# A change to a kernel

A Trainium2 kernel in raw Bass. Each change is traced through the code before it is run; then its result is given, and at the end why.

## The inputs

From the reference program:

~~~python
kernel_name = 'mk_seq_postln_d2_jaxref_r4_633cd6'
~~~

The reference program's inputs, by name, type and shape:

~~~text
L0_attn_x: float32 [4, 1024, 256]
L0_attn_A: float32 [16]
L0_attn_W_b: float32 [16, 256]
L0_attn_b_b: float32 [16]
L0_attn_W_c: float32 [256, 16]
L0_attn_b_c: float32 [256]
L0_attn_D: float32 [256]
L0_attn_W_t: float32 [1, 256]
L0_attn_b_t: float32 [1]
L0_attn_W_o: float32 [256, 256]
L0_attn_b_o: float32 [256]
L0_ffn_Wg: float32 [256, 8]
L0_ffn_W1: float32 [8, 256, 512]
L0_ffn_b1: float32 [8, 512]
L0_ffn_W2: float32 [8, 512, 256]
L0_ffn_b2: float32 [8, 256]
L1_attn_ln_w: float32 [256]
L1_attn_ln_b: float32 [256]
L1_attn_W_qkv: float32 [256, 768]
L1_attn_b_qkv: float32 [768]
L1_attn_W_proj: float32 [256, 256]
L1_attn_b_proj: float32 [256]
L1_ffn_w_gate: float32 [704, 256]
L1_ffn_w_up: float32 [704, 256]
L1_ffn_w_down: float32 [256, 704]
~~~

## The kernel

This version passes the check below. Parts that the changes do not touch are left out, as marked.

~~~python
from contextlib import ExitStack
import numpy as np
import concourse.bass as bass
from concourse import mybir
F32 = mybir.dt.float32
F32R = mybir.dt.float32r
U32 = mybir.dt.uint32
ALU = mybir.AluOpType
ACT = mybir.ActivationFunctionType
AX = mybir.AxisListType
P = 128
B, S, D = 4, 1024, 256
N = 16
TT = S // P
DC = D // P
HALF = 512
QW = HALF // 2
NH = S // HALF
E, HID = 8, 512
HC = HID // P
HEADS, DH = 16, 16
NP = HEADS // 2
NB = 4
CH = P // DH
KT = S // P
# ... lines 26 to 32 stand in the diff
IH = I // 2
BLK = 16
IC = (I + P - 1) // P
WP = 88
WT = I // WP
LN_EPS = 1e-5
STEP = float(2 ** 22 + 16)
BIG = 3.0e38
ST = 256
SA = ST // P
TILES = 2 * B * S // ST + E - 1
T2 = 2 * TT
# ... lines 45 to 48 left out
class Flow:
    def __init__(self, sem, per):
        self.sem, self.per, self.seen = sem, per, 0
    def inc(self, ins, times=1, by=1):
        ins.then_inc(self.sem, by)
        self.seen += times * by
    def wait(self, eng, b, n, ahead=0):
        eng.wait_ge(self.sem, b * self.per + (ahead * self.per + n))
class Count:
    def __init__(self, sem):
        self.sem, self.seen = sem, 0
    def inc(self, ins, by=1):
        ins.then_inc(self.sem, by)
        self.seen += by
    def wait(self, eng, n):
        eng.wait_ge(self.sem, n)
def transformer(nc, xT, state_cols, WtT, WbT, Wc4, WoT, Dv, bo, sel, Wg, W1, b1, W2, b2, rev,
                lnw_d, lnb_d, Wqkv, bqkv_d, Wproj, bproj, w_gate, w_up, w_down, ident_d, out):
    ctx = ExitStack()
    with ctx:
        def sb(name, shape, dt=F32):
            return ctx.enter_context(nc.sbuf_tensor(name, shape, dt))
# ... lines 71 to 87 left out
        X = sb("X", [P, TT, D])
# ... lines 89 to 123 left out
        upto = sb("upto", [P, E])
# ... lines 125 to 138 left out
        tab = sb("tab", [1, TILES], I32)
        b1t = sb("b1t", [P, TILES, HC])
        tmp1 = sb("tmp1", [P, TILES, HC])
        Qs = sb("Qs", [P, NB, S], F32R)
        Ks = sb("Ks", [P, NB, S], F32R)
        Qh = sb("Qh", [P, DC, S], F32R)
        Kh = sb("Kh", [P, DC, S], F32R)
        Ql1 = sb("Ql1", [P, S], F32R)
        Kl1 = sb("Kl1", [P, S], F32R)
        V = sb("V", [P, KT, HEADS, 32])
# ... lines 149 to 157 stand in the diff
        OTf = OT[:, :, :].rearrange("p g s -> p (g s)")
        Pf = [Pb[:, k, :, :].rearrange("p g n -> p (g n)") for k in range(2)]
        R2 = Vf[:, 0:TT * D].rearrange("p (t d) -> p t d", t=TT)
        Pbf = Pb[:, :, :, :].rearrange("p k g n -> p (k g n)")
        Qhf = Qh[:, :, :].rearrange("p c s -> p (c s)").bitcast(F32)
        Khf = Kh[:, :, :].rearrange("p c s -> p (c s)").bitcast(F32)
        xTb = [v[:, 2 * S * k:2 * S * (k + 1)].rearrange("p (c s) -> p c s", c=DC) for v in (OTf, Pbf) for k in range(2)]
        hh_sb = Kl1[:, :].bitcast(F32)
        aa = Vf[:, 3 * S:4 * S]
        bu = Vf[:, S:2 * S]
        Xa = [X[:, :, :], Qhf.rearrange("p (t d) -> p t d", t=TT)]
# ... lines 169 to 171 left out
        W1h, W1l = ([Qs[:, g + k, :].rearrange("p (c n) -> p c n", c=DC) for k in range(2)] for g in (0, 2))
        XTh, XTl = ([Ks[:, k, g * DC * ST:(g + 1) * DC * ST].rearrange("p (c n) -> p c n", c=DC) for k in range(2)] for g in range(2))
# ... lines 174 to 178 left out
        highhot = [entry(v[:, 0:2 * TT * COLS], COLS) for v in (
            Khf, XT[:, :, :].rearrange("p c s -> p (c s)"), X[:, :, :].rearrange("p t d -> p (t d)"), Qhf)]
        GT = XT[:, 0, 0:HALF].rearrange("p (c o n) -> p c o n", c=DC, o=DC)
# ... lines 182 to 187 left out
        OP = OTf.rearrange("p (u n) -> p u n", u=NP)
        Ql = [OT[:, 3, :], Ql1[:, :]]
        Kl = [OT[:, 2, :], Kl1[:, :]]
        ON = [Pb[:, k, 0, 0:D] for k in range(2)]
# ... lines 192 to 201 left out
        PS = ctx.enter_context(nc.psum_tensor("PS", [P, 8, HALF], F32))
# ... lines 203 to 206 left out
        s_const = sem("s_const")
        s_pro = sem("s_pro")
        s_proA = sem("s_proA")
        s_scan = sem("s_scan")
        s_proT = sem("s_proT")
        s_wq = sem("s_wq")
        s_wld = [sem(f"s_wld{w}") for w in range(3)]
        s_late = sem("s_late")
        s_wqn = sem("s_wqn")
        s_wtr = sem("s_wtr")
# ... lines 217 to 237 stand in the diff
            "l0", "ve", "rs", "nm", "xn", "lc", "rd", "df", "ee", "mk", "rk", "ah", "lw", "lh", "ix", "py", "mid0", "mid1",
            "tab", "b1", "w1a", "w1b", "w2a", "w2b", "xa", "xb", "xc", "b2a", "b2b", "wgs", "wgc", "gt", "gte", "gw", "hm", "ht", "hte", "hw",
# ... lines 240 to 251 stand in the diff
            before = [k for k in range(max(0, i - 8), i) if slot_bank(k) == slot_bank(i)]
            return before[-1] + 1 if before else 0
        halves = (range(0, TT // 2), range(TT // 2, TT))
        block = ctx.enter_context(nc.Block())
        wt_sb = Vf[:, 0:64].rearrange("p (c n) -> p c n", c=DC)
        wb_sb = Vf[:, 64:128].rearrange("p (c n) -> p c n", c=DC)
        wc_sb = Vf[:, 128:192].rearrange("p (c n) -> p c n", c=DC)
        wo_sb = Vf[:, 192:192 + 2 * D].rearrange("p (c n) -> p c n", c=DC)
        cols = sb("cols", [P, 7])
        bo_sb = sb("bo_sb", [1, D])
        sel_sb = sb("sel_sb", [1, 32])
        WN = [Khf[0:WP, :].rearrange("p (t k) -> p t k", t=WT),
              XT[:, :, :].rearrange("p c s -> p (c s)")[0:WP, :].rearrange("p (t k) -> p t k", t=WT),
              X[:, :, :].rearrange("p t d -> p (t d)")[:, 0:DC * I].rearrange("p (t k) -> p t k", t=DC)]
# ... lines 266 to 279 left out
        def _(sp):
            def load(dst, src, done=s_const):
                sp.dma_start(dst, src).then_inc(done, 16)
# ... lines 283 to 292 left out
            for b in range(B):
                sp.dma_start(xTb[b], xT.rearrange("(c p) s -> p c s", p=P)[:, :, b * S:(b + 1) * S]).then_inc(s_wq, 16)
# ... lines 295 to 302 left out
            def load_ffn(w, src):
                sp.dma_start(WN[w], src.rearrange("(t p) k -> p t k", p=WP if w < 2 else P)).then_inc(s_wld[w], 16)
            for b in range(B):
                sp.wait_ge(C["xn"].sem, TT * (b + 1))
                C[f"mid{b % 2}"].inc(sp.dma_start(x_mid[b * S:(b + 1) * S, :].rearrange("(t p) d -> p t d", p=P), Xa[b % 2]), by=16)
            sp.wait_ge(C["tab"].sem, 1)
            def load_w1(k):
                e = sp.value_load(tab[0:1, k:k + 1], min_val=0, max_val=E - 1)
                if k >= 2:
                    sp.wait_ge(C["wl"].sem, k - 1)
                C["w1a" if k % 2 == 0 else "w1b"].inc(sp.dma_start(
                    W1t[k % 2], W1[bass.ds(e, 1), :, :].rearrange("o (c p) n -> p (o c) n", p=P)), by=16)
                return e
            def load_w2(k, e):
                if k >= 2:
                    sp.wait_ge(C["yp"].sem, SA * (k - 1))
                if k == 0:
                    sp.wait_ge(C["ix"].sem, 2)
                C["w2a" if k % 2 == 0 else "w2b"].inc(sp.dma_start(
                    W2t[k % 2], W2[bass.ds(e, 1), :, :].rearrange("o (c p) n -> p (o c) n", p=P)), by=16)
                if k >= 2:
                    sp.wait_ge(C["ye"].sem, k - 1)
                C["b2a" if k % 2 == 0 else "b2b"].inc(sp.dma_start(
                    b2t[k % 2], b2[bass.ds(e, 1), :].to_broadcast([P, D])), by=16)
            def store_y(k):
                sp.wait_ge(C["ye"].sem, k + 1)
                C["sta" if k % 2 == 0 else "stb"].inc(sp.dma_start(
                    y_slot[k * ST:(k + 1) * ST, :].rearrange("(a p) d -> p a d", p=P), Ym[k % 2]), by=16)
            e_now = load_w1(0)
            for k in range(TILES):
# ... lines 333 to 338 left out
                if k in (1, 4, 7):
                    for q in range(2):
                        C[f"mid{q}"].wait(sp, 16 * B // 2)
# ... lines 342 to 344 left out
            sp.wait_ge(s_wev, len(turns))
            sp.wait_ge(s_one, 1)
            for k in range(NB):
                for a in range(2):
                    sp.dma_start(Ks[ROW * a + STACK:ROW * a + MROWS, k, :].bitcast(F32), ones[:, :]).then_inc(s_one, 16)
            for b in range(B):
                def stack(p):
                    k = p % NB
                    if p == NB:
                        F["qkv"].wait(sp, b, 8)
                    if p >= NB:
                        F["bp"].wait(sp, b, 2 * KT * (p - NB + 1))
                    for dst, high, parts in ((Qs, Qh, (0, 1, 0)), (Ks, Kh, (0, 0, 1))):
                        low = Ql if dst is Qs else Kl
                        if p == 0:
                            F["qkv"].wait(sp, b, 2 if dst is Qs else 4)
                        for a in range(1 if p == 0 and dst is Ks else 2):
                            h = 2 * p + a
                            c, r = h // CH, (h % CH) * DH
                            hi, lo = high[r:r + DH, c, :].bitcast(F32), low[c][r:r + DH, :].bitcast(F32)
# ... lines 365 to 388 stand in the diff
            pool.wait_ge(C["lw"].sem, 1)
            for b in range(2):
                for k in range(2):
                    for t in range(TT):
                        ins = pool.tensor_scalar(lowhot[b][:, k * TT + t, :], lane[:, :], low[:, b, k, t:t + 1],
                                                 token[:, b * TT + t:b * TT + t + 1], ALU.is_equal, ALU.mult)
            C["lh"].inc(ins)
            for q in range(2):
                C[f"mid{q}"].wait(pool, 16 * B // 2)
            pool.wait_ge(C["ix"].sem, 2)
            for k in range(TILES):
                if k >= 3:
                    pool.wait_ge(C["tp"].sem, k - 2)
                for a in range(SA):
                    C[("xa", "xb", "xc")[k % 3]].inc(pool.indirect_dma_start(
                        Xm[k % 3][:, a, :], None, x_mid[:, :], bass.IndirectOffsetOnAxis(idx[:, SA * k + a:SA * k + a + 1], 0)), by=16)
            pool.wait_ge(C["sta"].sem, 16 * ((TILES + 1) // 2))
            pool.wait_ge(C["stb"].sem, 16 * (TILES // 2))
            pool.wait_ge(C["py"].sem, 1)
            def fetch(b):
                F["xin"].inc(pool.dma_start(
                    Xin, x_mid.rearrange("(n p) d -> p n d", p=P)[:, bass.ds(b * TT, TT), :]), by=16)
                F["cp"].inc(pool.tensor_copy(posb[:, :, :], posy[:, bass.ds(b, 1), :, :].rearrange("p o k t -> p (o k) t")))
                F["svc"].inc(pool.tensor_copy(svb[:, :, :], sv[:, bass.ds(b, 1), :, :].rearrange("p o k t -> p (o k) t")))
            def gathers(groups):
                for g in groups:
                    for t in (2 * g, 2 * g + 1):
                        for k, dst in enumerate((Y1, Y2)):
                            F[f"gat{g}"].inc(pool.indirect_dma_start(
                                dst[:, t, :], None, y_slot[:, :], bass.IndirectOffsetOnAxis(posb[:, k, t:t + 1], 0)), by=16)
            def residual(b, ahead):
                F["xw"].wait(pool, b, TT, ahead)
                F["xn"].inc(pool.tensor_copy(X[:, :, :], XN))
            def first_keys(b, ahead):
                F["qkv"].wait(pool, b, 4, ahead)
                for row, part in enumerate((Kh[DH:2 * DH, 0, :].bitcast(F32), Kh[DH:2 * DH, 0, :].bitcast(F32), Kl[0][DH:2 * DH, :].bitcast(F32))):
                    at = ROW + row * DH
                    F["kst"].inc(pool.dma_start(Ks[at:at + DH, 0, :].bitcast(F32), part), by=16)
# ... lines 427 to 429 left out
            def sequence(b, more):
                if more:
                    F["vv"].wait(pool, b, TT)
                    F[f"stk{NB - 1}"].wait(pool, b, NP // NB * STK)
                    fetch(b + 1)
                    F["cp"].wait(pool, b, 1, 1)
                    for g in range(TT // 2):
                        F["pv"].wait(pool, b, PVS * (APART * g + 5 * KT - 4))
# ... lines 438 to 442 left out
                for k in range(2):
                    F["xr"].wait(pool, b, k + 1)
                    F["px"].inc(pool.tensor_tensor(blocks(xq[k]), X[:, 4 + 2 * k:6 + 2 * k, :].rearrange("p t (k w) -> p (t k) w", w=BLK),
# ... lines 446 to 455 left out
                if more:
# ... lines 457 to 459 left out
                    F["stk0"].wait(pool, b, STK - KST, 1)
                F["xa"].wait(pool, b, TT - 2 + TT // 2)
                F["xd"].wait(pool, b, 2 + TT // 2)
                F["outd"].inc(pool.dma_start(out.rearrange("(n p) d -> p n d", p=P)[:, bass.ds(b * TT, TT), :], OB), by=16)
# ... lines 464 to 476 left out
            pool.wait_ge(s_one, 1 + 16 * 2 * NB)
        @block.scalar
        def _(act):
# ... lines 480 to 482 left out
            C["gte"].inc(act.activation(XT[:, 0, 0:HALF], PS[:, 4, :], ACT.Copy))
            act.wait_ge(s_proT, 1)
            C["hm"].inc(act.activation(Hm, PS[:, 7, 0:D], ACT.Copy))
            act.wait_ge(s_proT, 2)
            act.wait_ge(s_pro, 2)
            act.activation(aa.rearrange('p (h n) -> p h n', h=NH), PS[:, 0:2, :], ACT.Exp, scale=-1.0, bias=cols[:, 6:7]).then_inc(s_proA, 1)
            act.activation(bu.rearrange('p (h n) -> p h n', h=NH), PS[:, 2:4, :], ACT.Identity, bias=cols[:, 2:3]).then_inc(s_proA, 1)
            act.wait_ge(C["ht"].sem, 1)
            C["hte"].inc(act.activation(XT[:, 1, 0:D], PS[:, 6, 0:D], ACT.Copy))
            act.wait_ge(C["gw"].sem, 1)
            C["gw"].inc(act.activation(Gm[:, :, D:DW], PS[:, 5, E:E + DC * E].rearrange("p (c e) -> p c e", c=DC), ACT.Copy))
            act.wait_ge(C["hw"].sem, 1)
            for b in range(B):
                ins = act.activation(Hz[32 * b:32 * b + 32, b, D:DW], PS[32 * b:32 * b + 32, 5, 4 * E:5 * E], ACT.Copy)
            C["hw"].inc(ins)
            act.wait_ge(s_scan, 1)
            act.activation(aa[:, :], aa[:, :], ACT.Exp, scale=cols[:, 0:1]).then_inc(s_proA, 1)
            def normalise(h):
# ... lines 501 to 504 left out
                C["rs"].inc(act.activation(y0[:, 0, 0:4], lnv[:, 0, 0:4], ACT.Exp, scale=-0.5))
# ... lines 506 to 508 left out
                for t in range(4):
                    C["xn"].inc(act.activation(Xa[q][:, 4 * (h % 2) + t, :], PS[:, 4 * (h % 2) + t, 0:D], ACT.Identity,
                                               scale=rsA[:, 4 * (h % 4) + t:4 * (h % 4) + t + 1],
                                               bias=nmA[:, 4 * (h % 4) + t:4 * (h % 4) + t + 1]))
            for h in range(2 * B):
                normalise(h)
                if h in (4, 7):
                    act.wait_ge(C["df"].sem, 1 + h // 7)
                    C["ee"].inc(act.activation(r1[:, 5, :], r1[:, 4, :], ACT.Exp))
            act.wait_ge(s_late, N_LATE)
            def x_turned(k):
# ... lines 520 to 522 left out
                C["te"].inc(act.activation(XTh[k % 2], PS[:, 0, :].rearrange("p (c n) -> p c n", c=DC), ACT.Copy))
            def first_high(k):
# ... lines 525 to 527 left out
                C["wh"].inc(act.activation(W1h[k % 2], W1t[k % 2], ACT.Copy))
# ... lines 529 to 532 left out
            for k in range(TILES):
# ... lines 534 to 543 left out
                if k in w_tile:
                    n = w_tile.index(k)
                    _, dst, rows, width = turns[n]
                    act.wait_ge(s_wtr, n + 1)
                    act.activation(dst, PS[0:rows, 1, 0:width], ACT.Copy).then_inc(s_wev, 1)
            def ahead_root(b, ahead):
# ... lines 550 to 552 left out
                F["rs"].inc(act.activation(y0[:, :, :], lnv[:, :, :], ACT.Exp, scale=-0.5))
            def next_rows(b, ahead, rows):
                F["nm"].wait(act, b, 1, ahead)
                for t in rows:
                    F["zn"].inc(act.activation(ZN[:, t, :], R[:, t, :], ACT.Identity, scale=rstd[:, 1, t:t + 1], bias=nmr[:, 1, t:t + 1]))
            def next_residual(rows):
                for t in rows:
                    F["xw"].inc(act.activation(XN[:, t, :], R[:, t, :], ACT.Identity, scale=rstd[:, 0, t:t + 1], bias=nmr[:, 0, t:t + 1]))
            def turned(b, ahead):
                for u in range(4):
                    c, th = u // 2, u % 2
                    F["trp"].wait(act, b, u + 1, ahead)
                    F["xt"].inc(act.activation(XT[:, c, th * HALF:(th + 1) * HALF], PS[:, u, :], ACT.Identity,
                                               scale=lnw[:, c:c + 1], bias=lnb[:, c:c + 1]))
            def qk_evac(b, ahead, units):
                for u in units:
                    F["qkp"].wait(act, b, u + 1, ahead)
                    c, w, th = u // 4, (u % 4) // 2, u % 2
                    dst = (Kh if w else Qh)[:, c, th * HALF:(th + 1) * HALF]
                    F["qka"].inc(act.activation(dst, PS[:, u % 4, :], ACT.Identity,
                                                bias=bqkv[:, w * DC + c:w * DC + c + 1]))
            def sequence(b, more):
                def evac_o(p):
                    F["pv"].wait(act, b, 2 * KT * (p + 1))
                    F["ov"].inc(act.activation(OP[:, p, :], PS[:, 7, :], ACT.Copy))
                def late_root(i):
                    F["vel"].wait(act, b, i + 1)
                    F["rsl"].inc(act.activation(ll[:, :], vl[:, :], ACT.Ln))
                    F["rsl"].wait(act, b, 2 * i + 1)
                    F["rsl"].inc(act.activation(yl[:, :], ll[:, :], ACT.Exp, scale=-0.5))
                def late_rows(i, rows):
                    F["nml"].wait(act, b, i + 1)
                    for t in rows:
                        F["xa"].inc(act.activation((OB if i else X)[:, t, :], R2[:, t, :], ACT.Identity, scale=rl[:, t:t + 1], bias=nl[:, t:t + 1]))
                qk_evac(b, 0, range(4, 8))
                for t in range(TT):
                    F["vp"].wait(act, b, t + 1)
                    if t == TT // 2:
# ... lines 591 to 607 stand in the diff
                for n in range(TT):
                    F["mp"].wait(act, b, n + 1)
                    for c in range(DC):
                        ins = act.activation(MT[:, c, n * P:(n + 1) * P], PS[:, 4 + n % 2, c * P:(c + 1) * P],
                                             ACT.Identity, bias=bqkv[:, 2 * DC + c:2 * DC + c + 1])
                    F["mt"].inc(ins)
                late_root(0)
                late_rows(0, range(2, TT))
                for k in range(2):
                    F["trp"].wait(act, b, 4 + k + 1)
                    w = 2 - k
                    for t in range(2 * k, 2 * k + w):
                        ins = act.activation(XT[:, :, t * P:(t + 1) * P],
                                             PS[:, 4 + k, t % 2 * D:(t % 2 + 1) * D].rearrange("p (c n) -> p c n", c=DC), ACT.Copy)
# ... lines 622 to 633 left out
                for t in range(TT):
# ... lines 635 to 642 left out
                    if t + 3 < TT:
                        n = t + 3
                        F["xl"].inc(act.activation(XT[:, :, n * P:(n + 1) * P],
                                                   PS[:, 5, D:2 * D].rearrange("p (c n) -> p c n", c=DC), ACT.Copy))
                    if t:
                        F["dp"].wait(act, b, t)
                    act.activation(HT[:, 0:4, :], PS[:, 4, :].rearrange("p (c n) -> p c n", c=4), ACT.Copy)
                    act.activation(HT[:, 4, :], PS[:, 5, 0:P], ACT.Copy)
                    F["htv"].inc(act.activation(HT[0:I - 5 * P, 5, :], PS[0:I - 5 * P, 5, P:2 * P], ACT.Copy))
# ... lines 652 to 672 left out
        def _(pe):
# ... lines 674 to 688 left out
            for m, w in enumerate((wt_sb, wb_sb)):
                for h in range(NH):
                    for c in range(DC):
                        for b in range(B):
                            ins = pe.matmul(PS[32 * b:32 * b + 32, 2 * m + h, :], w[:, c, :],
                                            xTb[b][:, c, h * HALF:(h + 1) * HALF], start=(c == 0), stop=(c == DC - 1),
                                            skip_group_check=True)
# ... lines 696 to 725 left out
            def warm(n, bank):
                for _ in range(n):
                    ins = pe.matmul(PS[:, bank, :], ident[:, :], wqkv[:, 0, 0:HALF], start=True, stop=True)
# ... lines 729 to 782 left out
            for k in range(TILES):
# ... lines 784 to 788 left out
                if k in w_tile:
# ... lines 790 to 793 left out
                    for p0, p1, at, src, w in turns[n][0]:
                        ins = pe.transpose(PS[p0:p1, 1, at:at + w], src, ident[0:w, 0:w])
                    ins.then_inc(s_wtr, 1)
            second_layer(TILES - 1)
            pe.wait_ge(s_one, 1 + 16 * 2 * NB)
# ... lines 799 to 807 left out
            def qk_unit(b, ahead, u):
                c, w, th = u // 4, (u % 4) // 2, u % 2
                if u >= 4:
                    F["qkv"].wait(pe, b, u - 3, ahead)
                for kc in range(DC):
                    if w:
                        tokens = XT[:, kc, th * HALF:(th + 1) * HALF].rearrange("p (i q) -> p i q", q=P)
# ... lines 815 to 820 left out
                F["qkp"].inc(ins)
            def sequence(b, more):
                for u in range(4, 8):
                    qk_unit(b, 0, u)
                def values(t):
                    same = [k for k in range(t) if value_bank(k) == value_bank(t)]
                    if same:
                        F["vv"].wait(pe, b, same[-1] + 1)
                    for kc in range(DC):
                        ins = pe.matmul(PS[:, value_bank(t), 0:D], XT[:, kc, t * P:(t + 1) * P], wqkv[:, kc, 2 * D:3 * D],
# ... lines 831 to 837 stand in the diff
                    if n == 0:
                        F["kst"].wait(pe, b, KST)
                    i = unit_slot(n)
                    if slot_free(i):
                        F["sld"].wait(pe, b, slot_free(i))
# ... lines 843 to 857 stand in the diff
                        if n >= 2 * UN + LATER and n % UN == LATER:
# ... lines 859 to 932 stand in the diff
                        F["on"].wait(pe, b, 2 * i - 2)
                    for p in range(NP):
                        ins = pe.transpose(PS[:, 2 * (i % 2) + p // 4, p % 4 * P:(p % 4 + 1) * P],
                                           OP[:, p, i * P:(i + 1) * P], ident[:, :])
                    F["op"].inc(ins)
                def project(n):
                    F["mt"].wait(pe, b, n + 1)
                    if n >= 2:
                        F["rr"].wait(pe, b, n - 1)
                    o = PS[:, 6 + n % 2, 0:D]
# ... lines 943 to 958 left out
                for _ in range(36):
                    pe.matmul(PS[:, 3, 0:P], ident[:, :], ident[:, :], start=True, stop=True)
                XQv = XQ.rearrange("p (t d) -> p t d", t=TT)
                def x_tile_turn(t, bank, at):
# ... lines 963 to 966 left out
                    for c in range(DC):
                        ins = pe.transpose(PS[:, bank, at + c * P:at + (c + 1) * P], XQv[:, t, c * P:(c + 1) * P], ident[:, :])
# ... lines 969 to 995 left out
                for t in range(TT):
                    if t + 1 < TT:
                        gate_up(t + 1)
                    elif more:
# ... lines 1000 to 1009 left out
                    elif t + 2 < TT:
# ... lines 1011 to 1031 left out
        def _(dve):
# ... lines 1033 to 1062 left out
            pro(dve.tensor_reduce(token[:, 0:1], below[:, :], AX.X, ALU.add))
# ... lines 1064 to 1093 left out
            def choose(g):
                dve.wait_ge(C["lc"].sem, 4 * (g + 1))
                for k in range(2):
                    L = a(0) if k == 0 else a(3)
                    pro(dve.tensor_reduce(one(k), L, AX.X, ALU.max))
                    pro(dve.tensor_tensor(a(1), L, bc(k), ALU.is_equal))
                    pro(dve.tensor_tensor(a(1), a(1), rv, ALU.mult))
                    pro(dve.tensor_reduce(one(2 + k), a(1), AX.X, ALU.max))
# ... lines 1102 to 1108 left out
            def place(g):
# ... lines 1110 to 1117 left out
                bb = slice(2 * g, 2 * g + 2)
                for k in range(2):
                    pro(dve.tensor_copy(which[:, bb, k, :], one(2 + k).rearrange("p (b t) -> p b t", t=TT)))
                    pro(dve.tensor_reduce(posr[:, bb, k, :], pick[:, k, :, :].rearrange("p (b t) e -> p b t e", t=TT), AX.X, ALU.add))
# ... lines 1122 to 1127 left out
            def weights(g):
                dve.wait_ge(C["ee"].sem, g + 1)
                bb = slice(2 * g, 2 * g + 2)
# ... lines 1131 to 1165 left out
            pro(dve.tensor_reduce(tiles_of[:, :], full[:, :, :], AX.X, ALU.add))
            pro(dve.tensor_tensor_scan(upto[:, :], ones_sq[:, 0:E], tiles_of[:, :], 0.0, ALU.mult, ALU.add))
            pro(dve.tensor_tensor(shift[:, :], upto[:, :], tiles_of[:, :], ALU.subtract))
# ... lines 1169 to 1175 left out
            pro(dve.tensor_reduce(flat(which), wide, AX.X, ALU.add))
# ... lines 1177 to 1179 left out
            dve.sem_inc(C["py"].sem, 1)
# ... lines 1181 to 1183 left out
            pro(dve.tensor_tensor(past[:, :, :], ke(upto[:, :]), kk, ALU.is_le))
            pro(dve.tensor_reduce(tv[:, :], past[:, :, 0:E - 1], AX.X, ALU.add))
# ... lines 1186 to 1204 left out
            def quant(src, parts, n, dst, xn, m):
# ... lines 1206 to 1208 left out
                yield dve.tensor_reduce(qmx[0:parts, 0:nb], v3(src), AX.X, ALU.max, apply_absolute_value=True)
# ... lines 1210 to 1218 left out
            def weight_quant():
                for w in range(3):
# ... lines 1221 to 1223 left out
                    for h in range(2):
                        sl = flat[:, h * n // 2:(h + 1) * n // 2]
                        for ins in quant(sl, parts, n // 2, sl, WQ1[0:parts, 0:n // 2], WQ2[0:parts, 0:n // 2]):
# ... lines 1227 to 1256 left out
            def row_statistics(src, rows, link):
                for t in rows:
                    ins = dve.bn_stats(st[:, t, :], src[:, t, :])
                link(ins)
                for t in rows:
                    ins = dve.bn_aggr(mv[:, t, :], st[:, t, :])
                link(ins)
            def combine(b, ahead, link, rows):
                F["svc"].wait(dve, b, 1, ahead)
                F["xin"].wait(dve, b, 16, ahead)
                for t in rows:
                    F[f"gat{t // 2}"].wait(dve, b, 64, ahead)
                    F["y1"].inc(dve.scalar_tensor_tensor(R[:, t, :], Y1[:, t, :], svb[:, 0, t:t + 1], Xin[:, t, :], ALU.mult, ALU.add))
                for t in rows:
                    F["y1"].wait(dve, b, t + 1, ahead)
                    F["y2"].inc(dve.scalar_tensor_tensor(R[:, t, :], Y2[:, t, :], svb[:, 1, t:t + 1], R[:, t, :], ALU.mult, ALU.add))
                F["y2"].wait(dve, b, rows[-1] + 1, ahead)
                row_statistics(R, rows, link)
            def linked(b, flow, count, ahead=0):
                def link(ins):
                    count[0] += 1
                    F[flow].inc(ins)
                    F[flow].wait(dve, b, count[0], ahead)
                return link
            def ahead_variance(link):
                link(dve.tensor_scalar(ve[:, 1, :], mv[:, :, 1], 1.0 + LN_EPS, LN_EPS * LN_EPS, ALU.mult, ALU.add))
                F["ve"].inc(dve.tensor_scalar(ve[:, 0, :], mv[:, :, 1], LN_EPS, None, ALU.add))
            def ahead_norm(b, ahead, link):
                F["rs"].wait(dve, b, 2, ahead)
                link(dve.tensor_tensor(yt[:, :, :], y0[:, :, :], y0[:, :, :], ALU.mult))
                link(dve.tensor_tensor(yt[:, :, :], yt[:, :, :], ve[:, :, :], ALU.mult))
                link(dve.tensor_scalar(yt[:, :, :], yt[:, :, :], -0.5, 1.5, ALU.mult, ALU.add))
                link(dve.tensor_tensor(rstd[:, :, :], yt[:, :, :], y0[:, :, :], ALU.mult))
                F["nm"].inc(dve.scalar_tensor_tensor(nmr[:, :, :], mv[:, :, 0].unsqueeze(1).to_broadcast([P, 2, TT]), -1.0,
                                                     rstd[:, :, :], ALU.mult, ALU.mult))
            def qk_low(b, ahead, units):
                for u in units:
                    c, w, th = u // 4, (u % 4) // 2, u % 2
                    F["qka"].wait(dve, b, u + 1, ahead)
                    hi, lo = ((Kh, Kl) if w else (Qh, Ql))
                    sl = slice(th * HALF, (th + 1) * HALF)
                    F["qkv"].inc(dve.scalar_tensor_tensor(lo[c][:, sl], PS[:, u % 4, :], bqkv[:, w * DC + c:w * DC + c + 1],
                                                          hi[:, c, sl].bitcast(F32), ALU.add, ALU.subtract))
                    F["qkv"].wait(dve, b, u + 1, ahead)
            def sequence(b, more):
                links = [0]
                link = linked(b, "chain", links)
                steps = [0]
                step = linked(b, "ahead", steps, 1)
# ... lines 1306 to 1308 left out
                def late_norm(i, last, own, ahead_units=((), ())):
                    link(last)
                    for t in range(TT):
                        ins = dve.bn_aggr(mvl[:, t, :], stl[:, t, :])
                    link(ins)
# ... lines 1314 to 1317 left out
                        F["xa"].wait(dve, b, TT - 2)
                    link(dve.tensor_tensor(tl[:, :], yl[:, :], yl[:, :], ALU.mult))
                    link(dve.tensor_tensor(tl[:, :], tl[:, :], vl[:, :], ALU.mult))
                    link(dve.tensor_scalar(tl[:, :], tl[:, :], -0.5, 1.5, ALU.mult, ALU.add))
                    link(dve.tensor_tensor(rl[:, :], tl[:, :], yl[:, :], ALU.mult))
                    F["nml"].inc(dve.scalar_tensor_tensor(nl[:, :], mvl[:, :, 0], -1.0, rl[:, :], ALU.mult, ALU.mult))
                    qk_low(b, 1, ahead_units[1])
                    for t in range(own):
                        F["xd"].inc(dve.tensor_scalar((OB if i else X)[:, t, :], R2[:, t, :], mvl[:, t, 0:1], rl[:, t:t + 1],
                                                      ALU.subtract, ALU.mult))
# ... lines 1328 to 1358 stand in the diff
                F["x2"].inc(ins)
                if more:
                    for g in range(TT // 2):
                        combine(b, 1, step, (2 * g, 2 * g + 1))
                    ahead_variance(step)
                def proj_add(n):
                    F["pr"].wait(dve, b, n + 1)
                    if n == 0:
                        F["x2"].wait(dve, b, 1)
                    F["rr"].inc(dve.tensor_tensor(R2[:, n, :], PS[:, 6 + n % 2, 0:D], X[:, n, :], ALU.add))
                def ffn_add(t):
                    F["dp"].wait(dve, b, t + 1)
                    F["dr"].inc(dve.tensor_tensor(R2[:, t, :], PS[:, 6 + t % 2, 0:D], X[:, t, :], ALU.add))
                for n in range(TT):
                    i, qh = n // 2, n % 2
# ... lines 1374 to 1377 left out
                    link(dve.reciprocal(rc[:, qh, :], heads[:, :, qh, DH]))
                    if n >= 2:
                        F["mp"].wait(dve, b, n - 1)
                    F["on"].inc(dve.tensor_tensor(ON[n % 2].rearrange("p (h d) -> p h d", d=DH), heads[:, :, qh, 0:DH],
                                                  rc[:, qh, :].unsqueeze(2).to_broadcast([P, HEADS, DH]), ALU.mult))
# ... lines 1383 to 1391 left out
                Xf = X[:, :, :].rearrange("p t d -> p (t d)")
                w = 2 * D
                def quant_x(g):
# ... lines 1395 to 1399 left out
                    sl_g = slice(g * w, (g + 1) * w)
                    for q, ins in enumerate(quant(Xf[:, sl_g], P, w, XQ[:, sl_g], XW[:, 0:w], XQ[:, sl_g])):
                        if q < 9:
                            link(ins)
                        else:
                            F["xq"].inc(ins)
                def scales_x(g):
                    F["xa"].wait(dve, b, 2 * g)
                    nb = w // BLK
                    sl_b = slice(g * nb, (g + 1) * nb)
                    link(dve.tensor_reduce(qmx[:, sl_b], Xf[:, g * w:(g + 1) * w].rearrange("p (k w) -> p k w", w=BLK), AX.X, ALU.max,
                                           apply_absolute_value=True))
                    link(dve.tensor_scalar(qsc[:, sl_b], qmx[:, sl_b], 1.0 / 6.0, 1e-12, ALU.mult, ALU.max))
                    link(dve.tensor_scalar(qmx[:, sl_b], qsc[:, sl_b], 1.0 + 2.0 ** -22, None, ALU.mult))
# ... lines 1414 to 1418 left out
                for t in range(TT):
# ... lines 1420 to 1427 left out
                    for q, ins in enumerate(quant(Hb, P, I, HQ, qn_h, qm_h)):
                        if q < 9:
                            link(ins)
# ... lines 1431 to 1434 left out
                    if more and t == 2:
                        ahead_norm(b, 1, step)
# ... lines 1437 to 1444 left out
                assert links[0] == CHAIN, links
                assert not more or steps[0] == AHEAD, steps
            first = [0]
            step = linked(0, "ahead", first)
            for g in range(TT // 2):
                combine(0, 0, step, (2 * g, 2 * g + 1))
            ahead_variance(step)
            ahead_norm(0, 0, step)
# ... lines 1453 to 1460 left out
def kernel(L0_attn_x, L0_attn_A, L0_attn_W_b, L0_attn_b_b, L0_attn_W_c, L0_attn_b_c, L0_attn_D, L0_attn_W_t,
# ... lines 1462 to 1471 left out
    arrays = dict(
        xT=f(L0_attn_x).reshape(B * S, D).T,
        state_cols=np.stack([pad(L0_attn_A), pad(L0_attn_b_t), pad(L0_attn_b_b), first], 1),
# ... lines 1475 to 1505 left out
~~~

## The check

Each version is built for the chip and then run in the instruction-level simulator with its race detector on. The run must end, and the outputs must be finite and agree with the reference within bounds. A version can fail by a data race, a semaphore race, a deadlock, NaN or inf, wrong values, a read of memory that it has not written, or a refusal by the build. The simulator fills memory that was never written with NaN and refuses most reads of bytes that still belong to an earlier tile.

## Change 1, to the kernel above

~~~diff
--- before.py
+++ after.py
@@ -26,7 +26,7 @@
 STACK = 3 * DH
 MROWS = STACK + 2
 ROW = 64
-LEAD, START = 12, 6
+LEAD, START = 12, 8
 APART, PVS = 4, 2
 SOON, LATER = 1, 4
 I = 704
@@ -149,9 +149,9 @@
         Pb = sb("Pb", [P, 2, 4, HALF])
         OT = sb("OT", [P, 4, S])
         MX = sb("MX", [P, 2, 2, TT, 2])
-        NM = sb("NM", [P, 2, TT])
-        NMs = sb("NMs", [P, 2, 2, TT], F32R)
-        MR = sb("MR", [4 * TT, 2, P], F32R)
+        NM = sb("NM", [P, 2, TT // 2])
+        NMs = sb("NMs", [P, 2, 2, TT // 2], F32R)
+        MR = sb("MR", [2 * TT, 2, P], F32R)
         ones = sb("ones", [2, S])
         rc = sb("rc", [P, 2, HEADS])
         Vf = V[:, :, :, :].rearrange("p k h c -> p (k h c)")
@@ -217,21 +217,23 @@
         s_wev = sem("s_wev")
         s_one = sem("s_one")
         s_room = sem("s_room")
-        UN = 2 * TT * 2
-        SLOTS = NP * UN + NP
+        UN = 2 * TT
+        NU = 2 * NP
+        QT = TT // 2
+        SLOTS = NU * UN + NU
         STK, KST = 16 * 12, 16 * 3
         flows = dict(
             **{f"gat{g}": 16 * 4 for g in range(4)}, xin=16, cp=1, svc=1, y1=TT, y2=TT,
             ve=1, rs=2, nm=1, vel=2, rsl=4, nml=2, zn=TT, xn=1, xw=TT, xa=TT - 2 + TT // 2, xd=2 + TT // 2, x2=1, vm=1, trp=4 + 2, xt=4 + 2, xl=TT - 3,
-            qkp=8, qka=8, qkv=8, vp=TT, vv=TT, **{f"stk{k}": NP // NB * STK - (0 if k else KST) for k in range(NB)}, kst=KST, mrow=16 * 2 * NP,
-            slp=SLOTS, sld=SLOTS, nms=NP,
+            qkp=8, qka=8, qkv=8, vp=TT, vv=TT, **{f"stk{k}": NP // NB * STK - (0 if k else KST) for k in range(NB)}, kst=KST, mrow0=16 * 2 * NU // 2, mrow1=16 * 2 * NU // 2,
+            slp=SLOTS, sld=SLOTS, nms=NU,
             bp=2 * KT * NP, ex=2 * KT * NP, pv=2 * KT * NP, ov=NP,
             op=TT // 2, on=TT, mp=TT, mt=TT, pr=TT, rr=TT,
             xq=2, xr=2, px=8, xm=2, xp=2, gup=TT, sg=TT, hh=TT, hq=TT, htp=TT, htv=TT, dp=TT, dr=TT,
             outd=16, ahead=0, chain=0,
         )
         F = {k: Flow(sem("f_" + k), v) for k, v in flows.items()}
-        CHAIN, AHEAD = 132, 13
+        CHAIN, AHEAD = 148, 13
         F["ahead"].per = AHEAD
         F["chain"].per = CHAIN
         C = {k: Count(sem("c_" + k)) for k in (
@@ -240,12 +242,14 @@
             "tp", "te", "tl", "wh", "wl", "hp", "hr", "yp", "ye", "sta", "stb")}
         def unit_slot(n):
             return n + (1 + max(0, n - UN - LATER) // UN if n >= UN + SOON else 0)
-        def turn_slot(p):
-            if p + 1 == NP:
+        def turn_slot(u):
+            if u + 1 == NU:
                 return SLOTS - 1
-            return UN * (p + 1) + (LATER if p else SOON) + p
+            return UN * (u + 1) + (LATER if u else SOON) + u
         def slot_bank(i):
             return (4, 5, 6, 0, 1, 2)[i % 6] if i < UN else 4 + (i - UN) % 3
+        def weights_of(n):
+            return Pb[:, n // 2 % 2, 2 * (n % 2):2 * (n % 2) + 2, :]
         def value_bank(t):
             return (7, 3)[t % 2]
         def slot_free(i):
@@ -365,24 +369,28 @@
                             for row, part in enumerate(parts):
                                 at = ROW * a + row * DH
                                 F[f"stk{k}"].inc(sp.dma_start(dst[at:at + DH, k, :].bitcast(F32), lo if part else hi), by=16)
-                def maxima_row(p):
-                    F["sld"].wait(sp, b, turn_slot(p) + 1)
+                def maxima_row(u):
+                    p, qh = u // 2, u % 2
+                    F["sld"].wait(sp, b, turn_slot(u) + 1)
                     if p >= NB:
                         F["bp"].wait(sp, b, 2 * KT * (p - NB + 1))
                     for a in range(2):
-                        r, at = ROW * a + STACK, 2 * a * TT
-                        F["mrow"].inc(sp.dma_start(
-                            Qs[r:r + 2, p % NB, :].rearrange("o (t q) -> o t q", t=TT).bitcast(F32),
-                            MR[at:at + 2 * TT, p % 2, :].bitcast(F32)), by=16)
-                for p in range(NB - 1):
+                        r, at = ROW * a + STACK, 2 * a * QT
+                        F[f"mrow{qh}"].inc(sp.dma_start(
+                            Qs[r:r + 2, p % NB, qh * HALF:(qh + 1) * HALF].rearrange("o (t q) -> o t q", t=QT).bitcast(F32),
+                            MR[at:at + 2 * QT, u % 2, :].bitcast(F32)), by=16)
+                stack(0)
+                stack(1)
+                maxima_row(0)
+                for p in range(2, NB):
                     stack(p)
-                maxima_row(0)
-                stack(NB - 1)
+                    maxima_row(p - 1)
                 for p in range(NB, NP):
-                    maxima_row(p - NB + 1)
+                    for u in range(2 * (p - NB) + NB - 1, 2 * (p - NB) + NB + 1):
+                        maxima_row(u)
                     stack(p)
-                for p in range(NP - NB + 1, NP):
-                    maxima_row(p)
+                for u in range(2 * (NP - NB) + NB - 1, NU):
+                    maxima_row(u)
         @block.gpsimd
         def _(pool):
             pool.memset(ones[:, :], 1.0).then_inc(s_one, 1)
@@ -591,17 +599,13 @@
                         F["xn"].wait(act, b, 1)
                     F["vv"].inc(act.activation(V[:, t, :, 0:DH], PS[:, value_bank(t), 0:D].rearrange("p (h d) -> p h d", d=DH),
                                                ACT.Copy))
-                for p in range(NP):
-                    for kt in range(KT):
-                        for qh in range(2):
-                            n = 2 * (KT * p + kt) + qh
-                            F["bp"].wait(act, b, n + 1)
-                            if n >= 4:
-                                F["pv"].wait(act, b, n - 3)
-                            F["ex"].inc(act.activation(Pb[:, kt % 2, 2 * qh:2 * qh + 2, :],
-                                                       PS[:, 2 * qh:2 * qh + 2, :], ACT.Exp, scale=0.25))
-                            if kt == 0 and p > 0 and qh == 0:
-                                evac_o(p - 1)
+                for n in range(NU * KT):
+                    F["bp"].wait(act, b, n + 1)
+                    if n >= 4:
+                        F["pv"].wait(act, b, n - 3)
+                    F["ex"].inc(act.activation(weights_of(n), PS[:, 2 * (n % 2):2 * (n % 2) + 2, :], ACT.Exp, scale=0.25))
+                    if n > 2 and n % (2 * KT) == 1:
+                        evac_o(n // (2 * KT) - 1)
                 evac_o(NP - 1)
                 if more:
                     ahead_root(b, 1)
@@ -831,7 +835,7 @@
                                         start=(kc == 0), stop=(kc == DC - 1))
                     F["vp"].inc(ins)
                 def score_max(n):
-                    p, r = n // UN, n % UN
+                    p, r = n // (2 * UN), n % (2 * UN)
                     t, kh, a = r // 4, r % 4 // 2, r % 2
                     if r == 0:
                         F[f"stk{p % NB}"].wait(pe, b, (p // NB + 1) * STK - (0 if p % NB else KST))
@@ -843,15 +847,15 @@
                     rows = slice(ROW * a, ROW * a + STACK)
                     F["slp"].inc(pe.matmul(PS[:, slot_bank(i), :], Qs[rows, p % NB, t * P:(t + 1) * P],
                                            Ks[rows, p % NB, kh * HALF:(kh + 1) * HALF], start=True, stop=True))
-                def turn_max(p):
-                    i = turn_slot(p)
-                    F["nms"].wait(pe, b, p + 1)
+                def turn_max(u):
+                    i = turn_slot(u)
+                    F["nms"].wait(pe, b, u + 1)
                     F["sld"].wait(pe, b, slot_free(i))
-                    F["slp"].inc(pe.transpose(PS[0:4 * TT, slot_bank(i), 0:P],
+                    F["slp"].inc(pe.transpose(PS[0:2 * TT, slot_bank(i), 0:P],
                                               NMs[:, :, :, :].rearrange("p a k t -> p (a k t)").bitcast(F32), ident[:, :]))
                 issued = [0]
                 def maxima(upto):
-                    while issued[0] < min(upto, NP * UN):
+                    while issued[0] < min(upto, NU * UN):
                         n = issued[0]
                         if n == UN + SOON:
                             turn_max(0)
@@ -859,74 +863,70 @@
                             turn_max(n // UN - 1)
                         score_max(n)
                         issued[0] += 1
-                def transposed_scores(p, kt, qh):
-                    n = 2 * (KT * p + kt) + qh
+                def transposed_scores(n):
+                    u, kt = n // KT, n % KT
+                    p, qh = u // 2, u % 2
+                    if kt == 0:
+                        F[f"mrow{qh}"].wait(pe, b, 16 * 2 * (p + 1))
                     if n >= 2:
                         F["ex"].wait(pe, b, n - 1)
                     for a in (1, 0):
                         rows = slice(ROW * a, ROW * a + MROWS)
-                        ins = pe.matmul(PS[:, 2 * qh + a, :], Ks[rows, p % NB, kt * P:(kt + 1) * P],
+                        ins = pe.matmul(PS[:, 2 * (n % 2) + a, :], Ks[rows, p % NB, kt * P:(kt + 1) * P],
                                         Qs[rows, p % NB, qh * HALF:(qh + 1) * HALF], start=True, stop=True)
                     F["bp"].inc(ins)
-                def weigh(m, qh):
-                    p, kt = m // KT, m % KT
-                    if kt == 0 and p:
+                def weigh(n):
+                    u, kt = n // KT, n % KT
+                    p, qh = u // 2, u % 2
+                    if kt == 0 and qh == 0 and p:
                         F["ov"].wait(pe, b, p)
-                    F["ex"].wait(pe, b, 2 * m + qh + 1)
+                    F["ex"].wait(pe, b, n + 1)
                     for c in range(2):
                         for a in range(2):
                             j = 2 * a + c
                             ins = pe.matmul(PS[32 * j:32 * j + 32, 7, qh * QW:(qh + 1) * QW], V[:, kt, 2 * p + a, :],
-                                            Pb[:, kt % 2, 2 * qh + a, c * QW:(c + 1) * QW],
-                                            start=(kt == 0 and qh == 0), stop=(kt == KT - 1), skip_group_check=True)
+                                            weights_of(n)[:, a, c * QW:(c + 1) * QW],
+                                            start=(kt == 0), stop=(kt == KT - 1), skip_group_check=True)
                     F["pv"].inc(ins)
                 def keep_warm(n, a=0):
                     for k in range(n):
                         at = ROW * ((a + k) % 2)
                         pe.matmul(PS[:, 3 if at else 7, :], Qs[at:at + STACK, 0, 0:P], Ks[at:at + STACK, 0, 0:HALF], start=True, stop=True)
+                def fill(n):
+                    for _ in range(n):
+                        pe.matmul(PS[:, 7, :], Qs[0:STACK, 0, 0:P], Ks[0:STACK, 0, 0:HALF], start=True, stop=True)
                 maxima(3)
                 F["qkv"].wait(pe, b, 5)
                 values(0)
                 F["qkv"].wait(pe, b, 8)
                 for t in range(1, TT):
-                    maxima(4 * t + 1)
-                    F["vv"].wait(pe, b, t)
-                    keep_warm(2, 1)
-                    maxima(4 * t + 3)
+                    maxima(2 * t + 2)
                     values(t)
                 maxima(UN)
                 F["vv"].wait(pe, b, TT)
-                keep_warm(18)
+                keep_warm(6)
                 maxima(UN + SOON)
-                keep_warm(7, 1)
+                keep_warm(4, 1)
                 for n in range(SOON, START):
                     maxima(UN + n + 1)
                     keep_warm(3, (n + 1) % 2)
                 F["vm"].wait(pe, b, 1)
-                FIRST = 12
-                LAST = (NP * UN - UN - LEAD) // 4
-                for m in range(NP * KT):
-                    p, kt = m // KT, m % KT
-                    if kt == 0:
-                        F["mrow"].wait(pe, b, 16 * 2 * (p + 1))
-                    ahead = UN + min(LEAD + 4 * m, START + 5 * m)
-                    step = UN + min(LEAD + 4 * (m + 1), START + 5 * (m + 1)) - ahead
-                    apart = FIRST <= m < LAST
-                    for qh in range(2):
-                        if apart:
-                            maxima(ahead + 2 * qh + 1)
-                        transposed_scores(p, kt, qh)
-                        maxima(ahead + (2 if not qh else step if apart else 3))
-                        if apart:
-                            weigh(m - 1, qh)
-                    if not apart:
-                        for qh in range(2 if m else 0):
-                            weigh(m - 1, qh)
-                        maxima(ahead + step)
-                        if m == LAST:
-                            turn_max(NP - 1)
-                for qh in range(2):
-                    weigh(NP * KT - 1, qh)
+                ahead = lambda n: UN + min(LEAD + 2 * n, START + 5 * n // 2)
+                LAST = (NU * UN - UN - LEAD) // 2
+                for n in range(NU * KT):
+                    if n == LAST + 2:
+                        turn_max(NU - 1)
+                    maxima(ahead(n) + 1)
+                    transposed_scores(n)
+                    maxima(ahead(n + 1))
+                    if n < 2:
+                        fill(2)
+                    elif n == 2 or n % (2 * KT) != 2:
+                        if n > 3 and n % (2 * KT) == 3:
+                            weigh(n - 3)
+                        weigh(n - 2)
+                for n in range(NU * KT - 2, NU * KT):
+                    weigh(n)
                 F["ov"].wait(pe, b, NP)
                 def heads_turn(i):
                     if i >= 2:
@@ -1328,31 +1328,32 @@
                 qk_low(b, 0, range(4, 8))
                 def row_maxima(lo, hi):
                     for n in range(lo, hi):
-                        p, r = n // UN, n % UN
+                        p, r = n // (2 * UN), n % (2 * UN)
                         t, kh, a = r // 4, r % 4 // 2, r % 2
                         i = unit_slot(n)
                         F["slp"].wait(dve, b, i + 1)
                         F["sld"].inc(dve.tensor_reduce(MX[:, p % 2, a, t, kh:kh + 1], PS[:, slot_bank(i), :], AX.X, ALU.max))
-                def negated_maxima(p):
-                    F["sld"].wait(dve, b, unit_slot(UN * (p + 1) - 1) + 1)
-                    link(dve.tensor_reduce(NM[:, :, :], MX[:, p % 2, :, :, :], AX.X, ALU.max, negate=True))
+                def negated_maxima(u):
+                    tiles = slice(u % 2 * QT, (u % 2 + 1) * QT)
+                    F["sld"].wait(dve, b, unit_slot(UN * (u + 1) - 1) + 1)
+                    link(dve.tensor_reduce(NM[:, :, :], MX[:, u // 2 % 2, :, tiles, :], AX.X, ALU.max, negate=True))
                     link(dve.tensor_copy(NMs[:, :, 0, :], NM[:, :, :]))
                     F["nms"].inc(dve.tensor_tensor(NMs[:, :, 1, :], NM[:, :, :], NMs[:, :, 0, :].bitcast(F32), ALU.subtract))
-                def maxima_rows(p):
-                    i = turn_slot(p)
+                def maxima_rows(u):
+                    i = turn_slot(u)
                     F["slp"].wait(dve, b, i + 1)
-                    if p >= 2:
-                        F["mrow"].wait(dve, b, 16 * 2 * (p - 1))
-                    F["sld"].inc(dve.tensor_copy(MR[:, p % 2, :], PS[0:4 * TT, slot_bank(i), 0:P]))
+                    if u >= 2:
+                        F[f"mrow{u % 2}"].wait(dve, b, 16 * 2 * (u // 2))
+                    F["sld"].inc(dve.tensor_copy(MR[:, u % 2, :], PS[0:2 * TT, slot_bank(i), 0:P]))
                 row_maxima(0, UN)
-                for p in range(NP):
-                    negated_maxima(p)
-                    gap = LATER if p else SOON
-                    if p + 1 < NP:
-                        row_maxima(UN * (p + 1), UN * (p + 1) + gap)
-                    maxima_rows(p)
-                    if p + 1 < NP:
-                        row_maxima(UN * (p + 1) + gap, UN * (p + 2))
+                for u in range(NU):
+                    negated_maxima(u)
+                    gap = LATER if u else SOON
+                    if u + 1 < NU:
+                        row_maxima(UN * (u + 1), UN * (u + 1) + gap)
+                    maxima_rows(u)
+                    if u + 1 < NU:
+                        row_maxima(UN * (u + 1) + gap, UN * (u + 2))
                 F["xn"].wait(dve, b, 1)
                 for t in range(TT):
                     ins = dve.scalar_tensor_tensor(X[:, t, :], X[:, t, :], 2.0, bproj_sb[:, :], ALU.mult, ALU.add)
~~~

### Trace

1. Hunks in order.
- `START` goes from 6 to 8.
- `NM`, `NMs` and `MR` are halved for four query tiles.
- `UN` becomes 16 and `NU` 16, with `QT` 4 and `SLOTS` 272. `mrow` splits into `mrow0` and `mrow1`; `nms`, `CHAIN`, `turn_slot` and `weights_of` change.
- SP: `maxima_row(u)` is per half pair, interleaved with `stack`.
- ACT: the exponential loop becomes flat over 128 units, and `evac_o` moves.
- PE: index maps, `turn_max`, `transposed_scores`, `weigh`, the new `fill` and the main schedule. Banks are 0-3 for scores, 4-6 for maxima and 7 for output.
- DVE: row maxima, negation and transposed rows per half.

2. Slot map. n=16 gives slot 16 and n=17 gives 18; `turn_slot(0)` is 16+1+0=17. n=35 gives 36, `turn_slot(1)` is 32+4+1=37 and n=36 gives 38. n=244 gives 244+1+14=259 and `turn_slot(14)` is 240+4+14=258. n=255 gives 270 and turn 15 takes 271. All 272 slots are used once. PE issues turn 0 before n=17, turns 1 to 14 at `n % UN == LATER` (36 to 244), and turn 15 separately. The DVE order with `gap` is the same, so every `slp` and `sld` count means the same slot on both engines.

3. Do banks collide at the change from six banks to three? Slots 12, 13, 14 and 15 use banks 4, 5, 6 and 0; slots 16, 17 and 18 use 4, 5 and 6. `slot_free(16)` finds 12, within its eight-slot look-back, and waits for 13. Slots 15, 10 and 11 are the last in banks 0, 1 and 2. `transposed_scores(0)` writes banks 0 and 1, and n=1 writes 2 and 3. Before n=0 PE waits `mrow0` >= 32. That DMA follows SP's `sld` wait for slot 17, which follows all DVE reads of slots 0-15. Bank 3 was drained by `F["vv"].wait(pe, b, TT)`. Closed.

4. The value phase loses `vv.wait(t)` together with the warming matmuls that needed it. `values(t)` keeps its own wait on `same[-1] + 1`. `maxima(2*t+2)` runs from 4 at t=1 to 16 at t=7. `maxima(4)` is the first to touch bank 0, after `qkv` 8, so the QK evacuation is finished. `keep_warm(6)` comes after `vv` TT. Closed.

5. Maxima data. u=n//16 covers t=4*(u%2) to 4*(u%2)+3 with both kh and a. `MX[:, u // 2 % 2, :, tiles, :]` is [P,2,4,2], which reduces to `NM` [P,2,4]. `NMs` flattens to 2*2*4=16 columns, so the transpose output is 16 partitions, matching `PS[0:2 * TT...]` and `MR` with 16. Row a*8+k*4+t is sliced at `2 * a * QT` = 0 or 8, eight rows into [2,4,128], whose row o is k. The destination columns are `qh * HALF`, those `transposed_scores` reads. Every byte of rows 48-49 and 112-113 for that half is written before the read.

6. Reuse of the single `NMs`. DVE overwrites it for u+1 only after `maxima_rows(u)` waited for the transpose's `slp`. `MR[:, u % 2]` for u=2 waits `mrow0` >= 32, for u=3 `mrow1` >= 32, and for u=15 `mrow1` >= 224, which is u=13 complete.

7. Can the next DMA meet an earlier `mrow` wait? The DMA of u+2 needs `sld` of the copy for u+2, and that copy waited until the DMAs of u had all landed on the same semaphore. The Trainium skill's DMA page warns about two DMAs in flight sharing one semaphore. Here the only pair in flight is the two of one u, and every wait asks for both (32 per u). Splitting by parity makes this exact. Per sequence each gets 8*32=256, equal to its `per`.

8. CHAIN: `negated_maxima` has two `link` calls, now 16 times instead of 8, so 132+16=148. It agrees with the assertion. `nms` is 16, `bp`, `ex` and `pv` stay 128, `sld` is 256+16.

9. SP order: stack 0, 1, row 0, stack 2, row 1, stack 3, row 2, rows 3-4, stack 4, rows 5-6, stack 5, rows 7-8, stack 6, rows 9-10, stack 7, rows 11-15. All sixteen are present. Is there a cycle?
- Turn 0 is issued in the START loop at `maxima(18)`, before n=0 waits.
- ahead(5)=16+min(22,20)=36; n=5 calls `maxima(37)`, issuing turn 1, needed at n=8.
- Turn 2 (index 52) is issued at n=12, needed at n=16.
- Turn 3 (68, pair 2) goes at n=20, needed at 24; stack 2 is already queued.
- Turn 4 (84) goes at n=28, needed at 32.
- Stack 4 waits `bp` 16, and its index 128 is reached near n=50. It stands in front of row 5, needed at n=40.
- Row 6 needs index 116, pair 3, at n=44. Stack 5 waits `bp` 32 and is needed at index 160, near n=66.
- Row 8 needs 148 at n=60. Stack 6 waits `bp` 48, needed at 192, near n=82.
- Row 10 needs 180, pair 5, at n=76. Stack 7 waits `bp` 64, needed at 224, near n=98; row 11 is needed at n=88.
No cycle.

10. End: LAST=(256-16-12)//2=114, and turn 15 is issued at n=116. n=114 calls `maxima(257)`, so all 256 are out. Slot 271 is bank 4 and waits slot 268. Row 15 is needed at n=120. Turn 14 goes at n=108, needed at 112.

11. Buffer reuse in `Qs`. `maxima_row(8)` (pair 4) waits `bp` 16, all of pair 0's score reads. Pair 7 waits 64, all of pair 3. Half 1 can be written while half 0 is read, but the columns are disjoint. `keep_warm` and `fill` read rows 0-47 or 64-111 of pair 0, not the maxima rows, and precede `bp` 16 on PE, whose matmuls complete in program order by the Trainium skill's TensorE page.

12. `Pb`: `weights_of` cycles through four buffers by n%4. ACT waits `pv` n-3, which is `weigh(n-4)` finished. PE's `ex` n-1 protects the two score banks of n-2.

13. Does the deferred weighing lose or reorder a unit? n=2 does 0; n=3 does 1; n=17 does 15; n=18 does none; n=19 does 16 and 17; n=20 does 18; n=127 does 125; the tail does 126 and 127. ACT evacuates pair 0 after exp 17, with `pv` 16 met by `weigh(15)` at PE n=17. `weigh(16)` waits `ov` 1. Transposed 18 and 19 need only exp 16 and 17, before the evacuation in ACT's queue. No cycle.

14. Does `start=(kt == 0)` at qh=1 destroy qh=0? The Trainium skill's PSUM page says a `first_mm` matmul clears written bits of the bank and quadrant, not data. By weighing order all eight kt of qh=0 are finished before qh=1 starts, so nothing more accumulates there. Its columns keep their values, and each quadrant j gets its own start. The old interleaving would have broken with this flag; the new order does not. `fill` writes bank 7 only at n=0 and n=1, before `weigh(0)`.

15. Pool's `pv` gates (72 to 96) still fall in pairs 4 and 5, 16 units each. Stack 7 still follows a pair 5 turn (before, turn 4 at index 164; now turn 10 at index 180). What `Y1`, `Y2` and `Xin` alias is left out, so this point cannot be traced further.

16. No fault found. The riskiest new access is the separate start of qh=1 in bank 7 beside finished qh=0 sums, closed by the sequential `n // KT` order with the `ov` wait. Next is the `mrow0`/`mrow1` handoff, closed by the wait in `maxima_rows`. The forecast is that the version passes, with the unseen aliases the remaining risk.

Verdict before the run: it passes the check (chance of passing: 88 in 100).

### Result

The version passed the check.

## Why change 1 passed

A near version failed with a data race:

~~~text
PsumBankConflict: PSUM bank conflict (core 0): Activation READ(PS) and the earlier PE WRITE(PS) both use PSUM bank 7, partitions 0-31, and nothing orders them: the earlier instruction is PE instruction #1874 and engine Activation is only synchronized with PE instructions through #1872.
Prior Instruction I-7931 :  PE Matmult wait:S[f_ex]>=9 out=[dt.float32@PS_set+3840:[[4096, 32], [1, 256]]] in=[dt.float32@Pb_set:[[4096, 128], [1, 256]], dt.float32@V_set:[[4096, 128], [1, 32]]] start_tensor_calc=True stop_tensor_calc=False tile_size=(128, 32) tile_position=(0, 0) 
[cut]
~~~

From that version to this one (the hunks that bear on the fault; one other is left out):

~~~diff
--- before.py
+++ after.py
@@ -229,5 +228,5 @@
             qkp=8, qka=8, qkv=8, vp=TT, vv=TT, **{f"stk{k}": NP // NB * STK - (0 if k else KST) for k in range(NB)}, kst=KST, mrow0=16 * 2 * NU // 2, mrow1=16 * 2 * NU // 2,
             slp=SLOTS, sld=SLOTS, nms=NU,
-            bp=2 * KT * NP, ex=2 * KT * NP, pv=2 * KT * NP, ov=NU,
+            bp=2 * KT * NP, ex=2 * KT * NP, pv=2 * KT * NP, ov=NP,
             op=TT // 2, on=TT, mp=TT, mt=TT, pr=TT, rr=TT,
             xq=2, xr=2, px=8, xm=2, xp=2, gup=TT, sg=TT, hh=TT, hq=TT, htp=TT, htv=TT, dp=TT, dr=TT,
@@ -582,8 +581,7 @@
                                                 bias=bqkv[:, w * DC + c:w * DC + c + 1]))
             def sequence(b, more):
-                def evac_o(u):
-                    sl = slice(u % 2 * QW, (u % 2 + 1) * QW)
-                    F["pv"].wait(act, b, KT * (u + 1))
-                    F["ov"].inc(act.activation(OP[:, u // 2, sl], PS[:, 7, sl], ACT.Copy))
+                def evac_o(p):
+                    F["pv"].wait(act, b, 2 * KT * (p + 1))
+                    F["ov"].inc(act.activation(OP[:, p, :], PS[:, 7, :], ACT.Copy))
                 def late_root(i):
                     F["vel"].wait(act, b, i + 1)
@@ -607,7 +605,7 @@
                         F["pv"].wait(act, b, n - 3)
                     F["ex"].inc(act.activation(weights_of(n), PS[:, 2 * (n % 2):2 * (n % 2) + 2, :], ACT.Exp, scale=0.25))
-                    if n >= KT and n % KT == EVAC:
-                        evac_o(n // KT - 1)
-                evac_o(NU - 1)
+                    if n > 2 and n % (2 * KT) == 1:
+                        evac_o(n // (2 * KT) - 1)
+                evac_o(NP - 1)
                 if more:
                     ahead_root(b, 1)
@@ -881,6 +879,6 @@
                     u, kt = n // KT, n % KT
                     p, qh = u // 2, u % 2
-                    if kt == 0 and u >= 2:
-                        F["ov"].wait(pe, b, u - 1)
+                    if kt == 0 and qh == 0 and p:
+                        F["ov"].wait(pe, b, p)
                     F["ex"].wait(pe, b, n + 1)
                     for c in range(2):
@@ -924,9 +922,11 @@
                     if n < 2:
                         fill(2)
-                    else:
+                    elif n == 2 or n % (2 * KT) != 2:
+                        if n > 3 and n % (2 * KT) == 3:
+                            weigh(n - 3)
                         weigh(n - 2)
                 for n in range(NU * KT - 2, NU * KT):
                     weigh(n)
-                F["ov"].wait(pe, b, NU)
+                F["ov"].wait(pe, b, NP)
                 def heads_turn(i):
                     if i >= 2:
~~~

The delicate place is PSUM bank 7, which holds both halves of a pair's output. ACT reads it, and unless a wait forbids it PE could already be weighing the next unit. The new version reads the bank once per pair. `F["pv"].wait(act, b, 2 * KT * (p + 1))` puts all 16 weighings of the pair before the read, and `if kt == 0 and qh == 0 and p:` with `F["ov"].wait(pe, b, p)` puts the read before the next pair's first weighing.

The near version evacuated each half. `evac_o(0)` waited for `pv` 8, while PE had an `ov` wait only for `u >= 2`, so `weigh(8)` was free to start. The message's PE write waits `f_ex` >= 9, which is `weigh(8)`. Its offset 3840 is 7*512+256, the qh=1 columns, on partitions 0-31. The ACT read is likely `evac_o(0)` on columns 0-255 (the message does not name it). Disjoint columns do not help: the Trainium skill's PSUM page states that two engines in one bank and quadrant collide whatever the address. That rule, applied by the checker as `PsumBankConflict`, decides the case.

The clears by `start=(kt == 0)` are harmless, since qh=0 is complete before qh=1 starts.

On a chip. No chip run of this version is shown, and a pass in the simulator leaves that open.

The trace in hindsight. The forecast was right. Step 13 decided it: `pv` 16 is met by `weigh(15)`, and `weigh(16)` waits `ov` 1, so the read of bank 7 stands between pairs. Step 14 closed the flag change by the order of the halves. Neither step said that a read of one half beside writes to the other would collide, which the near version shows.

The slot, turn, semaphore and `LAST` counts recount as given.

Step 15 rested on left-out aliases of `Y1`, `Y2` and `Xin`; the pass settles that doubt for the simulator only. The pass also agrees with the acyclic SP order in step 9 and the `CHAIN` of 148 in step 8.

To carry over. When a PSUM evacuation or the unit order of accumulation changes, check that every read by ACT is ordered both ways against every PE write in the same bank and quadrant, even where the columns are disjoint.
